# A change to a kernel

A Trainium2 kernel in Tile for eight cores. Each change is traced through the code before it is run; then its result is given, and at the end why.

## The inputs

From the reference program:

~~~python
kernel_name = 'mk_seq_postln_d1_jaxref_r8_b64897'
~~~

The reference program's inputs, by name, type and shape, before any split over the cores:

~~~text
L0_attn_x: bfloat16 [16, 512, 128]
L0_attn_W_disp: bfloat16 [128, 256]
L0_attn_W_val: bfloat16 [128, 128]
L0_attn_rel_pos_emb: bfloat16 [64, 16]
L0_attn_W_strain: bfloat16 [16, 16]
L0_attn_W_pos: bfloat16 [16, 16]
L0_attn_W_bond: bfloat16 [16, 1]
L0_attn_W_dmg: bfloat16 [16, 16]
L0_attn_b_dmg: bfloat16 [16]
L0_attn_W_dmg_out: bfloat16 [16, 1]
L0_attn_b_dmg_out: bfloat16 [1]
L0_attn_W_cproj: bfloat16 [128, 128]
L0_ffn_w1_w: bfloat16 [512, 128]
L0_ffn_w1_s: bfloat16 [512]
L0_ffn_w2_w: bfloat16 [512, 128]
L0_ffn_w2_s: bfloat16 [512]
L0_ffn_h1_w: bfloat16 [512, 512]
L0_ffn_h1_s: bfloat16 [512]
L0_ffn_h2_w: bfloat16 [512, 512]
L0_ffn_h2_s: bfloat16 [512]
L0_ffn_w3_w: bfloat16 [128, 512]
L0_ffn_w3_s: bfloat16 [128]
~~~

## The kernel

This version passes the check below.

~~~python
import numpy as np
import ml_dtypes
import concourse.bass as bass
from concourse import mybir
BF = mybir.dt.bfloat16
F32 = mybir.dt.float32
ACTF = mybir.ActivationFunctionType
OP = mybir.AluOpType
AX = mybir.AxisListType
NB = 2
T = 512
C = 128
NH = 16
HZ = 64
PAD = 64
W = PAD + 256 + 2
NCORE = 8
CHUNKS = [(0, 0, 256), (0, 256, 256), (1, 0, 256), (1, 256, 256)]
NEG = -1.0e30
def input_shard_spec():
    return {"L0_attn_x": (("core_a", "core_b", "hbm"), None, None)}
def _bf(a):
    return np.ascontiguousarray(a.astype(ml_dtypes.bfloat16))
def _window(t, dims, off):
    base = t[:]
    return bass.AP(base.tensor, base.offset + off, [list(base.ap[0])] + [list(d) for d in dims])
def kernel(tc, ins, outs):
    nc = tc.nc
    out = outs[0]
    x_d = ins["L0_attn_x"]
    dve, act, pe, pool, sp = nc.vector, nc.scalar, nc.tensor, nc.gpsimd, nc.sync
    r128 = np.arange(128)
    ident_d = nc.inline_tensor(_bf(np.eye(128)), name="ident_c")
    nident_d = nc.inline_tensor(_bf(-np.eye(128)), name="nident_c")
    bd_d = nc.inline_tensor(_bf((r128[:, None] // 16) == (r128[None, :] // 16)), name="bd_c")
    selrep_d = nc.inline_tensor(_bf((r128[:, None] % 16) == (r128[None, :] % 16)), name="selrep_c")
    j64 = np.arange(64)
    pick = (j64[None, :] % 16 == r128[:, None] % 16) & (j64[None, :] // 32 == (j64[None, :] % 32) // 16)
    pick_d = nc.inline_tensor(_bf(pick), name="pick_c")
    wm = np.zeros((128, 4, 32), np.float32)
    for p in range(2):
        for hf in range(2):
            for r in range(128):
                wm[r, p * 2 + hf, p * 16 + hf * 8 + r // 16] = 1.0
    wmask_d = nc.inline_tensor(_bf(wm.reshape(128, 128)), name="wmask_c")
    mask8 = np.where(np.arange(8)[None, :] >= (r128[:, None] // 16), 0.0, NEG).astype(np.float32)
    mask8_d = nc.inline_tensor(np.ascontiguousarray(mask8), name="mask8_c")
    with (
        tc.sbuf_pool(name="const", bufs=1) as cp,
        tc.sbuf_pool(name="big", bufs=1) as bp,
        tc.sbuf_pool(name="work", bufs=2) as wp,
        tc.tile_pool(name="dram", bufs=2, space=bass.MemoryType.DRAM) as dp,
        tc.psum_pool(name="ps_red", bufs=2) as pr,
        tc.psum_pool(name="ps_pp", bufs=1) as pq,
        tc.psum_pool(name="ps_acc", bufs=1) as pa,
        tc.psum_pool(name="ps_wrk", bufs=3) as pw,
        tc.manual_schedule(),
    ):
        def cload(name, src, shape, dt=BF, eng=sp):
            t = cp.tile(shape, dt, name=name)
            eng.dma_start(out=t[:], in_=src)
            return t
        def rep16(key, inner):
            a = ins[key][:]
            return bass.AP(a.tensor, a.offset, [[0, 8]] + inner)
        xc = [cp.tile([128, n // 128, 128], BF, name=f"xc{i}") for i, (_, _, n) in enumerate(CHUNKS)]
        def load_x(ci):
            b, t0, n = CHUNKS[ci]
            sp.dma_start(out=xc[ci][:], in_=x_d[b, t0:t0 + n].rearrange("(p i) c -> p i c", p=128))
        mhalf = cp.tile([128, 8], F32, name="mhalf")
        dummy = cp.tile([128, 1], F32, name="dummy")
        one = cp.tile([128, 1], F32, name="one")
        pool.memset(one[:], 1.0)
        pool.memset(dummy[:], 0.0)
        pool.memset(mhalf[:], -0.5)
        load_x(0)
        ident = cload("ident", ident_d[:], [128, 128], eng=act)
        act.activation(dummy[:], dummy[:], ACTF.Gelu)
        wdisp = cload("wdisp", ins["L0_attn_W_disp"][:], [128, 256])
        wdmg16 = cload("wdmg16", rep16("L0_attn_W_dmg", [[16, 16], [1, 16]]), [128, 16])
        bdm = cload("bdm", bd_d[:], [128, 128])
        wstr16 = cload("wstr16", rep16("L0_attn_W_strain", [[16, 16], [1, 16]]), [128, 16])
        vecs = cp.tile([128, 4], BF, name="vecs")
        with nc.allow_non_contiguous_dma(reason="tiny"):
            s = ins["L0_attn_W_pos"][:]
            wpos_r = cload("wpos_r", bass.AP(s.tensor, s.offset, [[16, 16], [0, 8], [1, 16]]), [16, 8, 16], eng=act)
            relT = cload("relT", ins["L0_attn_rel_pos_emb"][:].rearrange("j d -> d j"), [16, 64], eng=act)
            sp.dma_start(out=vecs[:, 0:1], in_=rep16("L0_attn_b_dmg", [[1, 16], [1, 1]]))
            nident = cload("nident", nident_d[:], [128, 128])
            sp.dma_start(out=vecs[:, 1:2], in_=rep16("L0_attn_W_bond", [[1, 16], [1, 1]]))
            sp.dma_start(out=vecs[:, 2:3], in_=rep16("L0_attn_W_dmg_out", [[1, 16], [1, 1]]))
            a = ins["L0_attn_b_dmg_out"][:]
            sp.dma_start(out=vecs[0:1, 3:4], in_=bass.AP(a.tensor, a.offset, [[0, 1], [1, 1]]))
        wmask = cload("wmask", wmask_d[:], [128, 128])
        wval = cload("wval", ins["L0_attn_W_val"][:], [128, 128])
        mask8 = cload("mask8", mask8_d[:], [128, 8], F32)
        PLAN = (("w1", 1, 4, 0), ("w2", 1, 4, 4), ("h1", 4, 4, 8), ("h2", 4, 4, 12), ("w3", 4, 1, 16))
        sb = cp.tile([128, 20], BF, name="ffn_sb")
        with nc.allow_non_contiguous_dma(reason="tiny"):
            for nm, ko, mo, o in PLAN:
                sp.dma_start(out=sb[:, o:o + mo], in_=ins[f"L0_ffn_{nm}_s"][:].rearrange("(m p) -> p m", p=128))
        raws = {
            nm: cload(f"raw_{nm}", ins[f"L0_ffn_{nm}_w"][:].rearrange("(m p) k -> p m k", p=128), [128, mo, ko * 128])
            for nm, ko, mo, o in PLAN
        }
        selrep = cload("selrep", selrep_d[:], [128, 128])
        wcp = cp.tile([128, 128], BF, name="wcp")
        wcp_src = ins["L0_attn_W_cproj"][:].rearrange("(h e) c -> e h c", e=8)
        for e in range(8):
            sp.dma_start(out=wcp[16 * e:16 * e + 16, :], in_=wcp_src[e])
        load_x(1)
        pick = cload("pick", pick_d[:], [128, 64])
        for ci in range(2, len(CHUNKS)):
            load_x(ci)
        wdmg = cp.tile([128, 128], BF, name="wdmg")
        wstr = cp.tile([128, 128], BF, name="wstr")
        bdmg = cp.tile([128, 1], F32, name="bdmg")
        P = cp.tile([128, 64], F32, name="P")
        Pn = cp.tile([128, 64], F32, name="Pn")
        g0 = [cp.tile([128, 1], BF, name=f"g0_{i}") for i in range(2)]
        wred = [cp.tile([128, 4, 32], BF, name=f"wred{i}") for i in range(2)]
        ones = cp.tile([1, 128], BF, name="ones")
        brow = cp.tile([1, 256], BF, name="brow")
        wf = cp.tile([128, 2], F32, name="wf")
        ST = [dict() for _ in CHUNKS]
        wT = {}
        def wrk(dt=F32):
            return pw.tile([128, 512], dt, name="wrk")
        def setup(ci):
            b, t0, n = CHUNKS[ci]
            fast = ci == 0
            S = ST[ci]
            nt = n // 128
            AT = [bp.tile([128, 4, W], BF, name=f"AT{q}", bufs=2) for q in range(2)]
            VT = bp.tile([128, W], BF, name="VT", bufs=2)
            VW = bp.tile([128, 8, 256 + 56], BF, name="VW", bufs=2)
            DD = bp.tile([128, 2, 256], BF, name="DD", bufs=2)
            S.update(AT=AT, VT=VT, VW=VW, DD=DD)
            if t0 == 0:
                pool.memset(AT[0][:, :, 0:PAD], 0.0)
            pt = wrk(BF)
            for i in range(nt):
                pe.transpose(pt[:, 128 * i:128 * i + 128], xc[ci][:, i, :], ident[:])
            xT = bp.tile([128, 256], BF, name="xT", bufs=2)
            dve.tensor_copy(
                xT[:, 0:n].rearrange("c (p i) -> c i p", i=nt), pt[:, 0:n].rearrange("c (i p) -> c i p", i=nt)
            )
            yield
            dT = bp.tile([128, 2, 256], BF, name="dT", bufs=2)
            def two_halves(lhs, rhs, dst):
                if fast:
                    for hf in (1, 0):
                        ps = wrk()
                        pe.matmul(ps[:, 0:n], lhs(hf), rhs(hf), start=True, stop=True)
                        if hf:
                            act.activation(dst[:, 1], ps[:, 0:n], ACTF.Copy)
                        else:
                            dve.tensor_copy(dst[:, 0], ps[:, 0:n])
                else:
                    ps = wrk()
                    for hf in range(2):
                        pe.matmul(ps[:, n * hf:n * hf + n], lhs(hf), rhs(hf), start=True, stop=True)
                    dve.tensor_copy(dst, ps[:, 0:2 * n].rearrange("p (a t) -> p a t", a=2))
            two_halves(lambda hf: wdisp[:, 128 * hf:128 * hf + 128], lambda hf: xT[:, 0:n], dT[:, :, 0:n])
            if fast:
                for w16, wt in ((wdmg16, wdmg), (wstr16, wstr)):
                    dve.tensor_tensor(
                        wt[:].rearrange("p (a b) -> p a b", b=16), w16[:].unsqueeze(1).broadcast_to([128, 8, 16]),
                        bdm[:].rearrange("p (a b) -> p a b", b=16), op=OP.mult,
                    )
                dve.tensor_copy(bdmg[:], vecs[:, 0:1])
            yield
            if t0 > 0:
                pool.tensor_copy(AT[0][:, :, 0:PAD], ST[ci - 1]["AT"][0][:, :, CHUNKS[ci - 1][2]:CHUNKS[ci - 1][2] + PAD])
            for br, wt in ((1, wdmg), (0, wstr)):
                dst = AT[0][:, 2 * br:2 * br + 2, PAD:PAD + n]
                two_halves(lambda hf: wt[:], lambda hf: dT[:, hf, 0:n], dst)
                if br == 1:
                    dve.tensor_scalar(DD[:, :, 0:n], dst, bdmg[:], None, op0=OP.subtract)
                    if fast:
                        ppos = wrk()
                        pe.matmul(ppos[:, 0:64], wpos_r[:].rearrange("p a b -> p (a b)"), relT[:], start=True, stop=True)
                        act.activation(Pn[:], ppos[:, 0:64], ACTF.Copy, scale=-1.0)
                else:
                    pool.tensor_copy(AT[1][:, :, 1:1 + PAD + n], AT[0][:, :, 0:PAD + n])
                if not fast:
                    yield
            if fast:
                yield
                dve.tensor_scalar(P[:], Pn[:], -1.0, None, op0=OP.mult)
                dve.tensor_copy(wf[:], vecs[:, 1:3])
                for i, sc in enumerate((P[:, 63:64], bdmg[:])):
                    act.activation(g0[i][:], sc, ACTF.Gelu)
                for i in range(2):
                    dve.tensor_scalar(wred[i][:].rearrange("p a b -> p (a b)"), wmask[:], wf[:, i:i + 1], None, op0=OP.mult)
                pool.memset(ones[:], 1.0)
                dve.tensor_copy(brow[:], vecs[0:1, 3:4].broadcast_to([1, 256]))
                yield
            if t0 == 0:
                pool.memset(VT[:, 0:PAD], 0.0)
            else:
                pool.tensor_copy(VT[:, 0:PAD], ST[ci - 1]["VT"][:, CHUNKS[ci - 1][2]:CHUNKS[ci - 1][2] + PAD])
            ps = wrk()
            pe.matmul(ps[:, 0:n], wval[:], xT[:, 0:n], start=True, stop=True)
            dve.tensor_copy(VT[:, PAD:PAD + n], ps[:, 0:n])
            for l in range(8):
                sp.dma_start(out=VW[16 * l:16 * l + 16, :, 0:n + 56], in_=VT[:, 8 - l:8 - l + n + 56])
            yield
        def ffn_setup():
            sf = cp.tile([128, 20], F32, name="ffn_sf")
            dve.tensor_copy(sf[:, 0:17], sb[:, 0:17])
            for nm, ko, mo, o in PLAN:
                raw = raws[nm]
                for m in range(mo):
                    dve.tensor_scalar(raw[:, m, :], raw[:, m, :], sf[:, o + m:o + m + 1], None, op0=OP.mult)
                yield
                tt = cp.tile([128, ko, mo * 128], BF, name=f"{nm}_T")
                for k in range(ko):
                    pt = wrk(BF)
                    for m in range(mo):
                        pe.transpose(pt[:, 128 * m:128 * m + 128], raw[:, m, 128 * k:128 * k + 128], ident[:])
                    dve.tensor_copy(tt[:, k, :], pt[:, 0:mo * 128])
                    if k % 2 == 1 or k == ko - 1:
                        yield
                wT[nm] = tt
        def keep_warm(k):
            t = pq.tile([128, 2, 512], F32, name="pp")
            for _ in range(k):
                pe.matmul(t[:, 0, :], ident[:], wT["h1"][:, 0, :], start=True, stop=True)
        def geo(ci, g, p):
            b, t0, n = CHUNKS[ci]
            c0 = 8 * g if t0 == 0 else 0
            k0 = 1 if (g == 0 and p == 0) else 0
            return n, c0, n - c0, k0
        TILES = {}
        def pre_pool(s):
            ci, g, p = s
            n, c0, n1, k0 = geo(ci, g, p)
            apt = wp.tile([128, 4, 2, 256], BF, name="apt", bufs=5)
            TILES[s] = dict(apt=apt)
            AT = ST[ci]["AT"]
            for k in range(k0, 4):
                L = 8 * g + 2 * k + p
                src, bias = AT[0][:, 0:2, PAD + c0:PAD + n], Pn[:, 63 - L:64 - L]
                if s == (0, 0, 0) and k > 1:
                    act.activation(apt[:, k, :, 0:n1], src, ACTF.Identity, bias=bias)
                else:
                    eng = dve if s == (0, 0, 0) or (s == (0, 0, 1) and k > 1) else pool
                    eng.tensor_scalar(apt[:, k, :, 0:n1], src, 1.0, bias, op0=OP.mult, op1=OP.add)
        def pre_dve(s):
            ci, g, p = s
            n, c0, n1, k0 = geo(ci, g, p)
            AT, DD, apt = ST[ci]["AT"], ST[ci]["DD"], TILES[s]["apt"]
            pre = wp.tile([128, 6, 2, 256], BF, name="pre", bufs=5)
            TILES[s]["pre"] = pre
            off = PAD + p + c0 - (8 * g + p)
            nd = 2 - k0
            dve.tensor_tensor(
                _window(pre, [[5 * 512, nd], [256, 2], [1, n1]], 5 * 512 * k0),
                _window(AT[p], [[-2, nd], [W, 2], [1, n1]], 2 * W + off - 2 * k0),
                _window(DD, [[0, nd], [256, 2], [1, n1]], c0), op=OP.subtract,
            )
            dve.tensor_tensor(
                pre[:, 1 + k0:5, :, 0:n1],
                _window(AT[p], [[-2, 4 - k0], [W, 2], [1, n1]], off - 2 * k0),
                apt[:, k0:4, :, 0:n1], op=OP.subtract,
            )
        def pre_pe(s):
            ci, g, p = s
            n, c0, n1, k0 = geo(ci, g, p)
            AT, DD = ST[ci]["AT"], ST[ci]["DD"]
            one = n <= 128
            pp = pq.tile([128, 2, 2, 128 if one else 256], F32, name="pp")
            TILES[s]["pp"] = pp
            for j in range(2):
                L = 8 * g + 2 * (2 + j) + p
                pe.matmul(
                    pp[:, j, :, 0:n1], ident[:], AT[0][:, 2:4, PAD + c0 - L:PAD + n - L], start=(j == 0 or not one), stop=False
                )
            for j in range(2):
                pe.matmul(pp[:, j, :, 0:n1], nident[:], DD[:, :, c0:n], start=False, stop=(j == 1 or not one))
        def gelu(s):
            ci, g, p = s
            n, c0, n1, k0 = geo(ci, g, p)
            tl = TILES[s]
            pre = tl["pre"]
            i0, i1 = 2 * k0, 6
            gl = wp.tile([128, 2, 2, 256], BF, name="gl", bufs=3)
            tl["gl"] = gl
            def from_psum():
                act.activation(gl[:, :, :, 0:n1], tl["pp"][:, :, :, 0:n1], ACTF.Gelu)
            if s == (0, 0, 0):
                from_psum()
            act.activation(pre[:, i0:i1, :, 0:n1], pre[:, i0:i1, :, 0:n1], ACTF.Gelu)
            if s != (0, 0, 0):
                from_psum()
        def red(s, from_psum):
            ci, g, p = s
            n, c0, n1, k0 = geo(ci, g, p)
            tl = TILES[s]
            if p == 0 and not from_psum:
                TILES["acc"] = pr.tile([128, 2, 256], F32, name="red")
            acc = tl["acc"] = TILES["acc"]
            if p == 0 and not from_psum:
                pe.matmul(acc[:, 1, 0:n1], ones[:], brow[:, 0:n1], start=True, stop=False)
            for br in (0, 1):
                for hf in range(2):
                    for k in range(4):
                        if (br == 1 and k >= 2) != from_psum:
                            continue
                        if k0 and k == 0:
                            rhs = _window(g0[br], [[0, n1]], 0)
                        elif br == 0:
                            rhs = tl["pre"][:, 1 + k, hf, 0:n1]
                        elif k < 2:
                            rhs = tl["pre"][:, 5 * k, hf, 0:n1]
                        else:
                            rhs = tl["gl"][:, k - 2, hf, 0:n1]
                        pe.matmul(
                            acc[32 * k:32 * k + 32, br, 0:n1], wred[br][:, 2 * p + hf, :], rhs,
                            start=False, stop=(p == 1 and hf == 1 and br == 1),
                            tile_position=(0, 32 * k),
                        )
        def logits(s):
            ci, g, p = s
            n, c0, n1, k0 = geo(ci, g, p)
            acc, lg = TILES[s]["acc"], ST[ci]["lg"]
            first = CHUNKS[ci][1] == 0
            th = wp.tile([128, 256], F32, name="th")
            act.activation(th[:, 0:n1], acc[:, 1, 0:n1], ACTF.Tanh, scale=0.5)
            dve.scalar_tensor_tensor(lg[:, g, c0:n], th[:, 0:n1], -5.0, acc[:, 0, 0:n1], op0=OP.mult, op1=OP.add)
            if first:
                dve.tensor_tensor(lg[:, g, c0:c0 + 8], lg[:, g, c0:c0 + 8], mask8[:], op=OP.add)
        def ln_stats(r, nt):
            st = wp.tile([128, 2, 6], F32, name="st")
            mv = wp.tile([128, 2, 2], F32, name="mv")
            for i in range(nt):
                dve.bn_stats(st[:, i, :], r[:, i, :])
            for i in range(nt):
                dve.bn_aggr(mv[:, i, :], st[:, i, :])
            ve = wp.tile([128, 2], F32, name="ve")
            dve.tensor_scalar(ve[:, 0:nt], mv[:, 0:nt, 1], 1e-5, None, op0=OP.add)
            rs = wp.tile([128, 2], F32, name="rs")
            pool.tensor_tensor(rs[:, 0:nt], ve[:, 0:nt], mhalf[:, 0:nt], op=OP.pow)
            return mv, rs
        def ln_apply(eng, r, nt, mv, rs, y):
            for i in range(nt):
                eng.tensor_scalar(y[:, i, :], r[:, i, :], mv[:, i, 0:1], rs[:, i:i + 1], op0=OP.subtract, op1=OP.mult)
        def maxes(ci):
            b, t0, n = CHUNKS[ci]
            nt = n // 128
            S = ST[ci]
            lg = S["lg"]
            m1 = wp.tile([128, 256], BF, name="m1")
            if "rm" in S:
                dve.tensor_tensor(m1[:, 0:n], S["rm"][:, 0:n], lg[:, 7, 0:n], op=OP.max)
            else:
                m4 = wp.tile([128, 4, 256], BF, name="m4")
                dve.tensor_tensor(m4[:, :, 0:n], lg[:, 0:4, 0:n], lg[:, 4:8, 0:n], op=OP.max)
                if n > 128:
                    yield
                m2 = wp.tile([128, 2, 256], BF, name="m2")
                dve.tensor_tensor(m2[:, :, 0:n], m4[:, 0:2, 0:n], m4[:, 2:4, 0:n], op=OP.max)
                dve.tensor_tensor(m1[:, 0:n], m2[:, 0, 0:n], m2[:, 1, 0:n], op=OP.max)
                yield
            pt = wrk(BF)
            for i in range(nt):
                pe.transpose(pt[:, 128 * i:128 * i + 128], m1[:, 128 * i:128 * i + 128], ident[:])
            mt = wp.tile([128, 2, 16], BF, name="mt")
            dve.tensor_reduce(
                mt[:, 0:nt, :], pt[:, 0:n].rearrange("p (i l h) -> p i h l", l=8, h=16), axis=AX.X, op=OP.max
            )
            mr = wp.tile([128, 2, 8, 16], BF, name="mr")
            dve.tensor_copy(mr[:, 0:nt], mt[:, 0:nt, :].unsqueeze(2).broadcast_to([128, nt, 8, 16]))
            yield
            pm = wrk(BF)
            for i in range(nt):
                pe.transpose(pm[:, 128 * i:128 * i + 128], mr[:, i].rearrange("p l h -> p (l h)"), ident[:])
            S["pm"] = pm
        def running_max(ci):
            n = CHUNKS[ci][2]
            S = ST[ci]
            lg = S["lg"]
            m3 = wp.tile([128, 3, 256], BF, name="m3")
            dve.tensor_tensor(m3[:, :, 0:n], lg[:, 0:3, 0:n], lg[:, 3:6, 0:n], op=OP.max)
            rm = S["rm"] = wp.tile([128, 256], BF, name="rm")
            dve.tensor_tensor(rm[:, 0:n], m3[:, 0, 0:n], m3[:, 1, 0:n], op=OP.max)
            dve.tensor_tensor(rm[:, 0:n], rm[:, 0:n], m3[:, 2, 0:n], op=OP.max)
            dve.tensor_tensor(rm[:, 0:n], rm[:, 0:n], lg[:, 6, 0:n], op=OP.max)
        def esub(ci, ga, gb):
            n = CHUNKS[ci][2]
            S = ST[ci]
            dve.tensor_tensor(
                S["E"][:, ga:gb, :], S["lg"][:, ga:gb, 0:n],
                S["pm"][:, 0:n].unsqueeze(1).broadcast_to([128, gb - ga, n]), op=OP.subtract,
            )
        def sums(ci):
            n = CHUNKS[ci][2]
            S = ST[ci]
            sm = wrk()
            for g in range(8):
                pe.matmul(sm[:, 0:n], selrep[:], S["E"][:, g, :], start=(g == 0), stop=(g == 7))
            S["sm"] = sm
        def weigh(eng, ci, g):
            n = CHUNKS[ci][2]
            S = ST[ci]
            prod = wp.tile([128, 8, n], BF, name="prod", bufs=4)
            eng.tensor_tensor(
                prod[:], S["E"][:, g, :].unsqueeze(1).broadcast_to([128, 8, n]),
                S["VW"][:, :, 56 - 8 * g:56 - 8 * g + n], op=OP.mult,
            )
            return prod
        def add_up(av, ci, g, prod, first=0, last=7):
            n = CHUNKS[ci][2]
            for e2 in range(2):
                for k in range(4):
                    pe.matmul(
                        av[32 * k:32 * k + 32, 0:n], pick[:, 32 * e2:32 * e2 + 32], prod[:, 2 * k + e2, :],
                        start=(g == first and e2 == 0), stop=(g == last and e2 == 1), tile_position=(0, 32 * k),
                    )
        def soft_bulk(ci):
            b, t0, n = CHUNKS[ci]
            S = ST[ci]
            yield from maxes(ci)
            E = S["E"] = wp.tile([128, 8, n], BF, name="E")
            esub(ci, 0, 4)
            if n > 128:
                yield
            esub(ci, 4, 8)
            yield 1
            act.activation(E[:], E[:], ACTF.Exp)
            yield
            sums(ci)
            yield
            rcp = wp.tile([128, 256], F32, name="rcp")
            dve.reciprocal(rcp[:, 0:n], S["sm"][:, 0:n])
            av = pa.tile([128, 512], F32, name="av")
            rushed = ci == len(CHUNKS) - 2
            order = [[j] for j in range(8)] if rushed else [[0], [1], [2, 3], [4], [5, 6], [7]]
            waiting = []
            for grp in order:
                waiting.append([(g, weigh(dve, ci, g)) for g in grp])
                if len(waiting) > (2 if rushed else 1):
                    for g, prod in waiting.pop(0):
                        add_up(av, ci, g, prod)
                yield
            for grp in waiting:
                for g, prod in grp:
                    add_up(av, ci, g, prod)
                yield
            at = S["at"] = wp.tile([128, 256], BF, name="at")
            dve.tensor_tensor(at[:, 0:n], av[:, 0:n], rcp[:, 0:n], op=OP.mult)
            yield
        def soft_last(ci):
            b, t0, n = CHUNKS[ci]
            S = ST[ci]
            ng = 512 // n
            act.activation(dummy[:], one[:], ACTF.Ln)
            for _ in maxes(ci):
                keep_warm(1)
            keep_warm(4)
            E = S["E"] = wp.tile([128, 8, n], BF, name="E")
            for j in range(0, 8, ng):
                esub(ci, j, j + ng)
                act.activation(E[:, j:j + ng], E[:, j:j + ng], ACTF.Exp)
            sm = wrk()
            for g in range(8):
                pe.matmul(sm[:, 0:n], selrep[:], E[:, g, :], start=(g == 0), stop=(g == 7))
            rcp = wp.tile([128, 256], F32, name="rcp")
            act.activation(rcp[:, 0:n], sm[:, 0:n], ACTF.Ln)
            act.activation(rcp[:, 0:n], rcp[:, 0:n], ACTF.Exp, scale=-1.0)
            act.activation(dummy[:], dummy[:], ACTF.Gelu)
            av = pa.tile([128, 512], F32, name="av")
            slow = [(g, weigh(pool, ci, g)) for g in (0, 1)]
            for g in range(2, 8):
                add_up(av, ci, g, weigh(dve, ci, g), first=2, last=1)
                if g < 7:
                    keep_warm(1)
            for g, prod in slow:
                add_up(av, ci, g, prod, first=2, last=1)
            at = S["at"] = wp.tile([128, 256], BF, name="at")
            dve.tensor_tensor(at[:, 0:n], av[:, 0:n], rcp[:, 0:n], op=OP.mult)
        def ffn(ci, tiles, y, alt=False):
            b, t0, n_all = CHUNKS[ci]
            nt_all = n_all // 128
            nt = len(tiles)
            n = nt * 128
            last = ci == len(CHUNKS) - 1
            at = ST[ci]["at"]
            i0 = tiles[0]
            tag = "b" if alt else ""
            mk = (lambda dt=F32: pr.tile([128, 512], dt, name="red")) if alt else wrk
            cpj = mk()
            atv = at[:, 0:n_all].rearrange("c (p i) -> c i p", i=nt_all)
            for i in range(nt):
                pe.matmul(cpj[:, 128 * i:128 * i + 128], atv[:, i0 + i, :], wcp[:], start=True, stop=True)
            r1 = wp.tile([128, 2, 128], F32, name="rr")
            dve.tensor_tensor(
                r1[:, 0:nt, :], cpj[:, 0:n].rearrange("p (i c) -> p i c", c=128), xc[ci][:, i0:i0 + nt, :], op=OP.add,
            )
            mv, rs = ln_stats(r1, nt)
            if alt:
                keep_warm(5)
            yield
            x1 = wp.tile([128, 2, 128], F32, name="x1")
            x1b = wp.tile([128, 2, 128], BF, name="x1b")
            ln_apply(dve, r1, nt, mv, rs, x1b)
            ln_apply(pool, r1, nt, mv, rs, x1)
            yield
            pt = mk(BF)
            for i in range(nt):
                pe.transpose(pt[:, 128 * i:128 * i + 128], x1b[:, i, :], ident[:])
            x1T = wp.tile([128, 256], BF, name="x1T")
            dve.tensor_copy(x1T[:, 0:n], pt[:, 0:n])
            yield
            gm = 512 // n
            w = 512
            h = wp.tile([128, 4, n], BF, name="h_a" + tag)
            for m0 in range(0, 4, gm):
                p1, p2 = mk(), mk()
                for pp, nm in ((p1, "w1"), (p2, "w2")):
                    for j in range(gm):
                        m = m0 + j
                        pe.matmul(pp[:, n * j:n * j + n], wT[nm][:, 0, 128 * m:128 * m + 128], x1T[:, 0:n], start=True, stop=True)
                if alt:
                    keep_warm(5)
                yield 1
                t1 = wp.tile([128, 512], F32, name="t1")
                act.activation(t1[:], p1[:], ACTF.Tanh, scale=0.5)
                dve.scalar_tensor_tensor(t1[:], t1[:], 1.0, p1[:], op0=OP.add, op1=OP.mult)
                dve.scalar_tensor_tensor(
                    h[:, m0:m0 + gm, :], t1[:].rearrange("p (j t) -> p j t", t=n), 0.5,
                    p2[:].rearrange("p (j t) -> p j t", t=n), op0=OP.mult, op1=OP.mult,
                )
            yield
            for nm, dst in (("h1", "h_b"), ("h2", "h_c")):
                h2 = wp.tile([128, 4, n], BF, name=dst + tag)
                pss = []
                for m0 in range(0, 4, gm):
                    ps = mk()
                    pss.append(ps)
                    for j in range(gm):
                        m = m0 + j
                        for k in range(4):
                            pe.matmul(ps[:, n * j:n * j + n], wT[nm][:, k, 128 * m:128 * m + 128], h[:, k, :], start=(k == 0), stop=(k == 3))
                yield 1
                for m0, ps in zip(range(0, 4, gm), pss):
                    act.activation(h2[:, m0:m0 + gm, :], ps[:].rearrange("p (j t) -> p j t", t=n), ACTF.Gelu)
                h = h2
                yield
            p3 = mk()
            for i in range(nt):
                for k in range(4):
                    pe.matmul(p3[:, 128 * i:128 * i + 128], h[:, k, 128 * i:128 * i + 128], wT["w3"][:, k, :], start=(k == 0), stop=(k == 3))
            r2 = wp.tile([128, 2, 128], F32, name="rr")
            dve.tensor_tensor(r2[:, 0:nt, :], p3[:, 0:n].rearrange("p (i c) -> p i c", c=128), x1[:, 0:nt, :], op=OP.add)
            mv, rs = ln_stats(r2, nt)
            yield
            ln_apply(dve, r2, nt, mv, rs, y[:, 128 * i0:128 * i0 + n].rearrange("p (i c) -> p i c", c=128))
        def new_y(ci):
            return cp.tile([128, CHUNKS[ci][2]], BF, name=f"y{ci}")
        def publish(ci, y):
            b, t0, n = CHUNKS[ci]
            nt = n // 128
            every = bp.tile([128, NCORE, nt * 128], BF, name="every", bufs=2)
            with tc.collective(replica_groups=[list(range(NCORE))], shared_outs=[every[:]], sems=1) as cc:
                (recv,) = cc.sems
                cc.remote_dma_broadcast_einops(every[:], y[:], remote_sem=recv, repeat="R p f -> S p R f")
                cc.wait_inc(recv, 16, acquire=[every[:]])
            ST[ci]["every"] = every
            yield
            if nt == 2:
                ov = out[:].rearrange("(r z) (m p i) c -> z m p r (i c)", z=NB, p=128, i=2)[b, t0 // 256]
            else:
                ov = out[:].rearrange("(r z) (m p) c -> z m p r c", z=NB, p=128)[b, t0 // 128]
            sp.dma_start(out=ov, in_=every[:])
            yield
        def post(ci):
            yield from soft_bulk(ci)
            y = new_y(ci)
            yield from ffn(ci, list(range(CHUNKS[ci][2] // 128)), y)
            yield from publish(ci, y)
        slots = [(ci, g, p) for ci in range(len(CHUNKS)) for g in range(8) for p in range(2)]
        NS = len(slots)
        bg = []
        def step(k=1, newest_first=False):
            for gen in (list(bg)[::-1] if newest_first else list(bg)):
                for _ in range(k):
                    try:
                        if next(gen):
                            break
                    except StopIteration:
                        bg.remove(gen)
                        break
        first_setup = setup(0)
        for _ in range(3):
            next(first_setup)
        pre_pool(slots[0])
        pre_dve(slots[0])
        pre_pe(slots[0])
        next(first_setup)
        for i in range(1, 3):
            pre_pool(slots[i])
            pre_dve(slots[i])
        pre_pool(slots[3])
        bg.append(first_setup)
        for i, s in enumerate(slots):
            ci, g, p = s
            if (g, p) == (0, 0):
                lg = ST[ci]["lg"] = bp.tile([128, 8, CHUNKS[ci][2]], F32, name="lg", bufs=2)
                if CHUNKS[ci][1] == 0:
                    pool.memset(lg[:, :, 0:64], NEG)
                if ci == 0:
                    bg.append(ffn_setup())
            if (g, p) == ((1, 0) if ci == 0 else (2, 0)) and ci + 1 < len(CHUNKS):
                bg.append(setup(ci + 1))
            if i + 4 < NS:
                pre_pool(slots[i + 4])
            if i + 3 < NS:
                pre_dve(slots[i + 3])
            gelu(s)
            if p == 0 and i > 0:
                prev = slots[i - 1]
                logits(prev)
                if prev[0] != ci:
                    bg.append(post(prev[0]))
            red(s, False)
            if i + 1 < NS:
                pre_pe(slots[i + 1])
            red(s, True)
            if ci == len(CHUNKS) - 1 and (g, p) == (7, 1):
                running_max(ci)
            step(2 if ci == len(CHUNKS) - 1 else 1)
        logits(slots[-1])
        keep_warm(4)
        soft_last(len(CHUNKS) - 1)
        while bg:
            step(1)
        ci = len(CHUNKS) - 1
        y = new_y(ci)
        streams = [ffn(ci, [0], y), ffn(ci, [1], y, alt=True)]
        while streams:
            for gen in list(streams):
                try:
                    next(gen)
                except StopIteration:
                    streams.remove(gen)
        for _ in publish(ci, y):
            pass
~~~

## The check

Each version is built for the chip and then run in the instruction-level simulator with its race detector on. The run must end, and the outputs must be finite and agree with the reference within bounds. A version can fail by a data race, a semaphore race, a deadlock, NaN or inf, wrong values, a read of memory that it has not written, or a refusal by the build. The simulator fills memory that was never written with NaN and refuses most reads of bytes that still belong to an earlier tile. Tile gives a tile its slot at its first write; tiles of one tag take their slots in the order in which the code first writes them, while other ready work may be reordered; a deadlock over slots is found when the kernel is built.

## Change 1, to the kernel above

~~~diff
--- before.py
+++ after.py
@@ -73,6 +73,8 @@
         pool.memset(one[:], 1.0)
         pool.memset(dummy[:], 0.0)
         pool.memset(mhalf[:], -0.5)
+        euler = cp.tile([128, 1], F32, name="euler")
+        pool.memset(euler[:], float(np.e))
         load_x(0)
         ident = cload("ident", ident_d[:], [128, 128], eng=act)
         act.activation(dummy[:], dummy[:], ACTF.Gelu)
@@ -423,13 +425,11 @@
             S = ST[ci]
             yield from maxes(ci)
             E = S["E"] = wp.tile([128, 8, n], BF, name="E")
-            esub(ci, 0, 4)
-            if n > 128:
-                yield
-            esub(ci, 4, 8)
-            yield 1
-            act.activation(E[:], E[:], ACTF.Exp)
-            yield
+            for j in (0, 4):
+                esub(ci, j, j + 4)
+                for i in (j, j + 2):
+                    pool.tensor_tensor(E[:, i:i + 2], euler[:].unsqueeze(2).broadcast_to([128, 2, n]), E[:, i:i + 2], op=OP.pow)
+                    yield
             sums(ci)
             yield
             rcp = wp.tile([128, 256], F32, name="rcp")
~~~

### Trace

1. The diff, hunk by hunk.
 - Hunk 1 adds `euler`, a constant F32 tile [128,1], filled by `pool.memset(euler[:], float(np.e))`.
 - Hunk 2, in `soft_bulk`, removes two `esub` halves, the ScalarE `ACTF.Exp` over `E`, and three yields. It adds a loop over `j` = 0, 4: one `esub` each, then two GpSimd `pow` operations on `E[:, i:i+2]`, with a yield after each. It touches the `E` tile, the PSUM tile `pm` (tag `wrk`, 3 slots), and the pace of each `post` generator.

2. `euler`. It is one F32 per partition, written before any use, in a `bufs=1` pool under its own name. `euler[:].unsqueeze(2)` is [128,1,1], broadcast to [128,2,n] with n = 256. Growth is a few bytes per partition, so no space question arises.

3. The `pow` operand order. `rs` is computed by `pool.tensor_tensor(rs, ve, mhalf, op=OP.pow)` with `mhalf` = -0.5, so in0 is the base and in1 the exponent. The new line has e as base and `E` as exponent, which is exp(E). Masked exponents near -1e30 give 0, and the others are at most about 0. Both inputs and the output are in SBUF, so the GpSimd ban on PSUM is respected. The output overwrites in1 element for element at the same addresses. The arithmetic closes.

4. Ordering of `E`. `esub` on VectorE writes `E[:, j:j+4]`, GpSimd reads and rewrites it, and `sums` on TensorE reads all eight groups after the fourth `pow`. Tile tracks these accesses and inserts the semaphores. The Trainium skill warns that consecutive Pool instructions are no barrier between Q7 cores, but each `pow` stays in its own partitions. No race is seen.

5. Yields. Does the new pace matter? Under `manual_schedule` the code order is the queue order, and `pm` now lives longer. Before: `pm` and `esub(0,4)` in call 4, then `esub(4,8)` in call 5. Now: `pm`, `esub(0,4)`, `pow` in call 4; `pow` in call 5; `esub(4,8)` only in call 6. Thus `pm` stays live across two rounds of the other generators instead of one. The total also grows from three yields to four.

6. Calls of `post(0)`, which is not rushed, after the change.
 - `maxes` yields in calls 1–3, the `pow` loop in 4–7, `sums` in 8.
 - The six groups take calls 9–14, the single leftover group 15, and `at` 16.
 - `ffn`: `r1` is 17, `x1` is 18, `x1T` is 19, the first `p1, p2` is 20, the second `p1, p2` is 21, their consumption 22.
 
 `post(0)` is appended in slot 16 before that slot's `step`, so call k falls in slot 15 + k. `post(1)` is appended in slot 32, so its call k falls in slot 31 + k. Both run at `step(1)` during chunk 2. `setup(3)` is appended at `(2, 0)` of chunk 2, slot 36, behind both in `bg`.

7. First trip, slots 19–21. `post(0)` writes `pm` in slot 19. In slot 20, `setup(2)` writes one `wrk` tile and copies it out at once. In slot 21, `esub(4,8)` frees `pm`. `ffn_setup` (13 yields from slot 0) and `setup(1)` have already ended. At most two of three slots are held, so this trip closes.

8. Slots 35–37, with `wrk` tiles in order of first write.
 - Slot 35: `post(0)` call 20 writes `p1, p2` and yields, so two are held. `post(1)` call 4 writes `pm`, the third.
 - Slot 36: `post(0)` call 21 reads `p1, p2` with Tanh and two `scalar_tensor_tensor`, freeing both, then writes a new `p1, p2` for `m0 = 2` and yields. `post(1)` call 5 does only a `pow`; `pm` is still awaited by `esub(4,8)`. `setup(3)` call 1 then runs `pt = wrk(BF)` and its transposes: a fourth live tile for three slots.
 - Slot 37: `post(0)` call 22 would free the second `p1, p2`; `post(1)` call 6 would free `pm`.

9. Can any holder be freed without passing the blocked instruction? Slot 36 puts `dve.tensor_copy(xT..., pt...)` on VectorE right after the transposes. The three releases need VectorE instructions of slot 37: the `scalar_tensor_tensor` pair reading `p1` and `p2`, and `esub(ci, 4, 8)` reading `pm`. All stand behind that copy. Under `manual_schedule` the code order is VectorE's queue order. So the copy waits for the transposes, the transposes wait for a slot, and every slot waits for an instruction behind the copy. This is a cycle whichever of the three slots `pt` is given.

10. Does the same count condemn the original pace? There `post(0)` has one call fewer before `ffn`: the first `p1, p2` falls in slot 34 and the second in slot 35, consumed in slot 36 without a new allocation. `post(1)` writes `pm` in slot 35 and finishes with it by `esub(4,8)` in slot 36, before `setup(3)` in the list. All three slots have releases ahead of `pt` in the queue, so the original has no cycle here. The added yield and the later second `esub` together create it.

11. Remaining places, briefly. `sm` is still written in one call and read by `reciprocal` in the next, and `E` keeps two buffers. PSUM totals are unchanged: 2 for `red`, 2 for `pp`, 1 for `av`, 3 for `wrk`, making 8 banks. The collective's code is untouched.

12. Weighing. The `pow` replacement is sound in values, engine and ordering. The pace is not: in slot 36 four `wrk` tiles are live for three slots, and all releases sit behind a VectorE copy that needs the fourth. With the written order kept, this is certain, and it would be met as a slot deadlock when the kernel is built, before any value is computed. The remaining doubt is whether the builder could hoist `esub(4,8)` ahead of the copy, which `tc.manual_schedule()` speaks against. The forecast is a deadlock.

Verdict before the run: it deadlocks (chance of passing: 6 in 100).

### Result

The version deadlocked.

~~~text
concourse.bass_interp.DeadlockException: Deadlock detected!
Tile wrk_1942 (needed by I-1943, InstMatmult from kernel.py::145) is waiting for a slot of tag 'wrk' (without tag= or offset=, a tile's tag is its name) of pool 'ps_wrk' (bufs=3); all of that tag's slots are held by wrk_1882, wrk_1930, wrk_1931.
If the tiles on a line above must be live at the same time, raise bufs= for their tag or give some of them another tag.
Core 0, ins I-1944, InstMatmult from kernel.py::145 deadlocked waiting for instruction I-1943, InstMatmult from kernel.py::145 to start in instruction I-1944
Core 0, ins I-1946, InstTensorCopy from kernel.py::147 deadlocked waiting for instruction I-1944, InstMatmult from kernel.py::145 to complete in instruction I-1946
Core 0, ins I-1946, InstTensorCopy from kernel.py::147 deadlocked waiting for instruction I-1943, InstMatmult from kernel.py::145 to complete in instruction I-1946
Core 0, ins I-1953, InstTensorTensor from kernel.py::260 deadlocked waiting for instruction I-1946, InstTensorCopy from kernel.py::147 to start in instruction I-1953
Core 0, ins I-1954, InstTensorTensor from kernel.py::265 deadlocked waiting for instruction I-1953, InstTensorTensor from kernel.py::260 to start in instruction I-1954
Core 0, ins I-1958, InstMatmult from kernel.py::321 deadlocked waiting for instruction I-1944, InstMatmult from kernel.py::145 to start in instruction I-1958
Core 0, ins I-1959, InstMatmult from kernel.py::321 deadlocked waiting for instruction I-1958, InstMatmult from kernel.py::321 to start in instruction I-1959
Core 0, ins I-1960, InstMatmult from kernel.py::321 deadlocked waiting for instruction I-1959, InstMatmult from kernel.py::321 to start in instruction I-1960
Core 0, ins I-1961, InstMatmult from kernel.py::321 deadlocked waiting for instruction I-1959, Ins
~~~

## Trying a fix

Steps 8 and 9 found this: `wrk_1942`, written by I-1943 at line 145, lacks a slot; holders `wrk_1930`, `wrk_1931` are likely `p1`, `p2`, and `wrk_1882` likely `pm`. The message is cut. The repair restores three yields and the second `esub` in the second call.

~~~diff
--- before.py
+++ after.py
@@ -430,5 +430,6 @@
                 for i in (j, j + 2):
                     pool.tensor_tensor(E[:, i:i + 2], euler[:].unsqueeze(2).broadcast_to([128, 2, n]), E[:, i:i + 2], op=OP.pow)
-                    yield
+                yield j // 4
+            yield
             sums(ci)
             yield
~~~

The yields become 0, 1 and a bare one, the pace of the passing kernel, also under `step(2)`. In slot 36 `post(0)` only consumes its second `p1, p2`, and `esub(4, 8)` precedes the `pt` of `setup(3)`, so every `wrk` release precedes the next need. Every `pow` stays on GpSimd and waits only for earlier work. The remaining risk is a value or build fault of the mixed F32 and BF `pow` that the deadlock hid, which looks small. Chance of passing: 90 in 100.

The patched version passed the check.

The run confirms the restored pace and, for the simulator, the mixed-dtype `pow`; the patched version was not run on a chip. The patch cures the fault and keeps every `pow` on GpSimd. It gives up the yield between the two `pow` operations of a half, so both enter the Pool queue before other generators continue. The printed code shows no other place to mend.

## Why change 1 failed

The deciding rule is that a tile that finds every slot of its tag held waits until one is released, and where every such release stands behind the waiting work in an in-order queue, none ever comes. The queue part rests on `tc.manual_schedule()`, under which the code order is the queue order. Before the change, the early `esub(ci, 4, 8)` and the shorter generator protected these lines: both releases came ahead of `setup(3)` in slot 36.

On a chip. The build stops while the instructions are being ordered, so no program exists and nothing reaches a chip.

The trace in hindsight. The forecast was right, by the true cause. Steps 8 and 9 decided it, and they hold, as does the count of the original in step 10. The result settles the doubt in step 12 about hoisting `esub(4,8)`: no such reordering rescued the build. The values of `pow`, argued in step 3, are settled for the simulator by the patched version, which keeps those lines. No second fault showed.

To carry over. When yields move inside a generator that is interleaved with others, recount per round how many tiles of a shared tag are live. Where the next tile would find every slot held, check that at least one holder can be released: none of its remaining accesses may stand, in its engine's queue, behind an instruction that waits, directly or through others, for that next tile.
